# A change to a kernel

A Trainium2 kernel in raw Bass. Each change is traced through the code before it is run; then its result is given, and at the end why.

## The inputs

The reference program's inputs, by name, type and shape:

~~~text
x: float32 [6250, 128]
src: int32 [100000]
dst: int32 [100000]
L0_gnn_W: float32 [128, 128]
L0_gnn_att_src: float32 [8, 16]
L0_gnn_att_dst: float32 [8, 16]
L0_gnn_bias: float32 [128]
L0_gnn_bn_gamma: float32 [128]
L0_gnn_bn_beta: float32 [128]
L1_gnn_W: float32 [128, 128]
L1_gnn_b: float32 [128]
L1_gnn_gamma: float32 [128]
L1_gnn_beta: float32 [128]
L2_gnn_W_pre: float32 [256, 128]
L2_gnn_b_pre: float32 [128]
L2_gnn_W_post: float32 [1664, 128]
L2_gnn_b_post: float32 [128]
L2_gnn_W_lin: float32 [128, 128]
L2_gnn_b_lin: float32 [128]
L2_gnn_gamma: float32 [128]
L2_gnn_beta: float32 [128]
L3_gnn_W_l: float32 [128, 128]
L3_gnn_b_l: float32 [128]
L3_gnn_W_r: float32 [128, 128]
L3_gnn_b_r: float32 [128]
L3_gnn_att: float32 [128]
L3_gnn_bias: float32 [128]
~~~

## The kernel

This version passes the check below. Parts that the changes do not touch are left out, as marked.

~~~python
import concourse.bass as bass
from concourse import mybir
from contextlib import ExitStack
import math
F32, I32, BF16 = mybir.dt.float32, mybir.dt.int32, mybir.dt.bfloat16
ALU, ACT, AX = mybir.AluOpType, mybir.ActivationFunctionType, mybir.AxisListType
P = 128
D = 128
N = 6250
E = 100000
TILES = -(-N // P)
LAST = N - (TILES - 1) * P
# ... lines 13 to 15 left out
GROUP = 8
# ... lines 17 to 22 left out
HEADS, HF = 8, 16
# ... lines 24 to 38 left out
def whole_program_tensors(nc, ctx):
    g = {"retired": None}
    def sb(name, shape, dt):
        g[name] = ctx.enter_context(nc.sbuf_tensor(name, shape, dt))
# ... lines 43 to 46 left out
    sb("iota_row", [P, P], F32)
# ... lines 48 to 50 left out
    sb("loc", [P, SPAD], F32)
# ... lines 52 to 90 left out
def wait(eng, sem, value):
    if isinstance(value, int) and value <= 0:
        return
    eng.wait_ge(sem, value)
# ... lines 95 to 148 left out
def build_steps(nc, g, x, src, dst, w, H0, XPA, lo_f, hi_f):
    with ExitStack() as ctx:
        def sb(name, shape, dt):
            return ctx.enter_context(nc.sbuf_tensor(name, shape, dt))
# ... lines 153 to 168 left out
        before = sb("before", [P, IT, SPAD], BF16)
# ... lines 170 to 205 left out
        HALF = SPAD // 2
# ... lines 207 to 279 left out
        with nc.Block() as block:
# ... lines 281 to 402 left out
            def _(dve):
                V = nc.vector
                n = [0]
                def step(ins):
                    n[0] += 1
                    ins.then_inc(v_done, 1)
                def then(ins):
                    step(ins)
# ... lines 411 to 434 left out
                V.tensor_copy(g["iota_row"][:], ints[:, 0:P]).then_inc(consts, 1)
# ... lines 436 to 440 left out
                V.tensor_scalar(first_of[:], g["iota_row"][:, 0:HEADS], -float(HF), g["iota_col"][:], ALU.mult, ALU.add).then_inc(ab_done, 1)
# ... lines 442 to 459 left out
                step(ins)
# ... lines 461 to 504 left out
                step(V.scalar_tensor_tensor(key[:], ef[:, :, P:2 * P], 1.0, v2[:], ALU.add, ALU.mult))
                row_statistics(6)
                step(V.tensor_scalar(b_loc[:], locp[:], -1.0, None, ALU.add))
# ... lines 508 to 514 left out
                for k in range(IT):
# ... lines 516 to 518 left out
                    V.tensor_scalar(g["loc"][:, cols(k)], ps_c[:, k % 2, 0:P], -1.0, None, ALU.add)
                    V.tensor_copy(g["chunk_src"][:, wide], ps_c[:, k % 2, 2 * P:2 * P + wide.stop - wide.start]).then_inc(edges_taken, 1)
                dve.wait_ge(near_in, 32)
                V.tensor_tensor(carried[:], key[:, :, 0], kprev[:, :, 0], ALU.is_equal).then_inc(first_step, 1)
                dve.wait_ge(first_step, 1)
                V.scalar_tensor_tensor(carried_own[:], key[:, :, 0], 0.0, carried[:], ALU.is_gt, ALU.mult).then_inc(first_step, 1)
                V.tensor_tensor(v[:], key[:], key[:, :, 0:1].to_broadcast([P, IT, P]), ALU.is_equal).then_inc(first_step, 1)
# ... lines 526 to 531 left out
                step(V.tensor_scalar(b_start[:], v[:], -BIG, None, ALU.mult))
                then(V.tensor_tensor(v2[:], key[:], knext[:], ALU.not_equal))
                step(V.tensor_scalar(b_end[:], v2[:], -BIG, None, ALU.mult))
# ... lines 535 to 602 left out
class ResidualNorm:
    def __init__(self, nc, g, ctx, name, norm, ch, products, rows_ring, residual=True):
# ... lines 605 to 607 left out
        def sb(n, shape, dt=F32):
            return ctx.enter_context(nc.sbuf_tensor(name + n, shape, dt))
# ... lines 610 to 664 left out
        V = self.nc.vector
# ... lines 666 to 699 left out
        V = self.nc.vector
# ... lines 701 to 752 left out
def gather_step(g, pool, table, out, step, gathered):
    pool.indirect_dma_start(out=out, out_offset=None, in_=table,
                            in_offset=bass.IndirectOffsetOnAxis(ap=g["src_idx"][:, step:step + 1], axis=0)).then_inc(gathered, 16)
def onehot_rows(nodes, loc, k):
    return (nodes[:].unsqueeze(1).to_broadcast([P, GROUP, P]),
            loc[:, bass.ds(k * GROUP, GROUP)].unsqueeze(2).to_broadcast([P, GROUP, P]))
def gat_pass(nc, g, table, XPA, ACC, lo_f, hi_f):
    heads, hd, AC = HEADS, HF, ACC.shape[2]
# ... lines 761 to 764 left out
    with ExitStack() as ctx:
        def sb(n, shape, dt=F32):
            return ctx.enter_context(nc.sbuf_tensor("e_" + n, shape, dt))
        def ps(n, shape):
            return ctx.enter_context(nc.psum_tensor("e_" + n, shape, F32))
# ... lines 770 to 774 left out
        S = sb("S", [P, 2, GROUP, P])
        exact = S[:, 0].rearrange("p s n -> p (s n)")[:, 0:TILES * heads].rearrange("p (t h) -> p t h", h=heads)
# ... lines 777 to 782 left out
        RH = sb("RH", [P, 2, GROUP, AC])
# ... lines 784 to 804 left out
        OUT = ps("OUT", [P, 3, 512])
# ... lines 806 to 811 left out
        before, beyond = ET[0:ROWS, 192:193], ET[0:ROWS, 200:201]
# ... lines 813 to 833 left out
        s_done = sem("s_done")
# ... lines 835 to 856 left out
        mm_done = sem("mm_done")
# ... lines 858 to 865 left out
        with nc.Block() as block:
# ... lines 867 to 894 left out
            def _(act):
# ... lines 896 to 903 left out
                def squares(k, b, steps):
                    if steps[0] == 0:
                        nc.scalar.copy(LOC[:, b, :], g["loc"][:, bass.ds(k * GROUP, GROUP)]).then_inc(loc_in, 1)
                        wait_alone(act, loc_in, k + 1, stood)
                        wait_alone(act, s_done, k, stood)
                    for s in steps:
                        ins = nc.scalar.activation(APART[:, s, :], g["iota_row"][:], ACT.Square, bias=LOC[:, b, s:s + 1], scale=-1.0)
# ... lines 911 to 914 left out
                def weights(k, b):
                    wait_alone(act, dif_done, k + 1, stood)
                    nc.scalar.activation(RH[:, b % 2, :, D:WC], DIF[:].rearrange("p h s -> p s h"), ACT.Exp).then_inc(exp_done, 1)
                    wait_alone(act, exp_done, k + 1, stood)
                    nc.scalar.copy(weight, RH[:, b % 2, :, D:WC]).then_inc(p_done, 1)
# ... lines 920 to 924 left out
                def onehots(k, b):
                    wait_alone(act, apart_done, 2 * k + 2, stood)
                    wait_alone(act, mm_done, GROUP * (k - 1), stood)
                    nc.scalar.activation(S[:, b % 2], APART[:], ACT.Relu, bias=g["ones"][:, 0:1], scale=-1.0).then_inc(s_done, 1)
                nc.scalar.activation(ACC[:].rearrange("p t c -> p (t c)"), g["ones"][:, 0:1].to_broadcast([P, TILES * AC]), ACT.Copy,
# ... lines 930 to 934 left out
                def body(k, i, b):
# ... lines 936 to 943 left out
                    onehots(k, b)
                in_groups_of_four(act, body)
            @block.vector
            def _(dve):
# ... lines 948 to 951 left out
                V.tensor_copy(iota_rep[:], g["iota_row"][0:SRC_ROWS, :].unsqueeze(2).to_broadcast([SRC_ROWS, P, COUNTED])).then_inc(numbered, 1)
# ... lines 953 to 963 left out
                for h in range(2):
                    cols = slice(h * STEPS // 2, (h + 1) * STEPS // 2)
                    ins = V.tensor_tensor(apart[:, cols], g["loc"][0:1, cols], OUT[0:1, h, 0:STEPS // 2], ALU.not_equal)
                ins.then_inc(start, 1)
                V.tensor_scalar(others[:], OUT[:, 2, 0:GROUPS], g["iota_col"][:], None, ALU.not_equal).then_inc(start, 1)
# ... lines 969 to 1012 left out
                def differences(k, b):
# ... lines 1014 to 1016 left out
                    V.tensor_tensor(RH[:, p, :, WC:AC], stab.rearrange("p h s -> p s h"),
                                    has[:, bass.ds(k * GROUP, GROUP)].unsqueeze(2).to_broadcast([P, GROUP, heads]), ALU.mult)
                def weighted_rows(k, b, parts):
                    if parts[0] == 0:
                        dve.wait_ge(p_done, k + 1)
                    for part in parts:
                        steps = slice(part * GROUP // 4, (part + 1) * GROUP // 4)
                        V.tensor_tensor(RH[:, b % 2, steps, 0:D].rearrange("p s (h f) -> p s h f", h=heads),
# ... lines 1025 to 1039 left out
                def add(k, tiles, steps):
                    for s in steps:
                        dst = ACC[:, bass.ds(tiles[s], 1), :].rearrange("p o c -> p (o c)")
                        if s % 3 == 0:
                            dve.wait_ge(mm_done, GROUP * k + min(s + 3, GROUP))
                        dve.wait_ge(acc_done, CHANGES * k + 3 + s)
                        V.tensor_tensor(dst, dst, OUT[:, s // 3, (s % 3) * AC:(s % 3 + 1) * AC], ALU.add).then_inc(acc_done, 1)
                def sources_apart(k):
                    wait(dve, counted, k)
                    cols = bass.ds(k * COUNTED, COUNTED)
                    V.tensor_tensor(eq_lo[:], iota_rep[:], lo_f[:, cols].unsqueeze(1).to_broadcast([SRC_ROWS, P, COUNTED]), ALU.is_equal)
                    V.tensor_tensor(eq_hi[:], iota_rep[:, 0:TILES, :], hi_f[:, cols].unsqueeze(1).to_broadcast([SRC_ROWS, TILES, COUNTED]),
                                    ALU.is_equal).then_inc(told_apart, 1)
# ... lines 1053 to 1084 left out
            def _(pe):
# ... lines 1086 to 1109 left out
                    nc.tensor.transpose(SB[:, 0:ROWS], CM[:], g["eye"][0:ROWS, 0:ROWS]).then_inc(stab_done, 1)
                def spread_factors(k):
                    pe.wait_ge(fac_done, k + 1)
                    nc.tensor.matmul(factors, fac[:].to_broadcast([ROWS, P]), eye_rows[:, :, 0],
                                     start=True, stop=True).then_inc(factors_done, 1)
                def sums(k, b, steps):
                    if steps[0] == 0:
                        pe.wait_ge(s_done, k + 1)
                    for s in steps:
                        if s % 3 == 0:
                            wait(pe, acc_done, CHANGES * (k - 1) + 3 + min(s + 3, GROUP) if not is_first(k) else 1)
                        if s % 2 == 0:
                            pe.wait_ge(rh_done, 4 * k + s // 2 + 1)
                        nc.tensor.matmul(OUT[:, s // 3, (s % 3) * AC:(s % 3 + 1) * AC], S[:, b % 2, s, :], RH[:, b % 2, s, :],
                                         start=True, stop=True).then_inc(mm_done, 1)
                for h in range(2):
                    nc.tensor.matmul(OUT[0:1, h, 0:STEPS // 2], g["eye"][:, P - 1:P], g["loc"][:, h * STEPS // 2:(h + 1) * STEPS // 2],
                                     start=True, stop=True)
                nc.tensor.matmul(OUT[:, 2, 0:GROUPS], g["ones"][0:1, :], g["loc"][0:1, 0:STEPS].rearrange("o (k s) -> o k s", s=GROUP)[:, :, 0],
                                 start=True, stop=True).then_inc(step_nodes, 1)
                def count(k):
                    pe.wait_ge(told_apart, k + 1)
                    for c in range(COUNTED):
                        ins = nc.tensor.matmul(HIST[:, 0:TILES], eq_lo[:, :, c], eq_hi[:, :, c],
                                               start=(is_first(k) and c == 0), stop=(isinstance(k, int) and k == COUNTS - 1 and c == COUNTED - 1))
                    ins.then_inc(counted, 1)
                tiles = tiles_of(0)
                pe.wait_ge(split_done, 5)
                destinations(0, 0, tiles)
                tiles = tiles_of(1)
                turn_scores(0, 0)
                destinations(1, 1, tiles)
                def body(k, i, b):
                    if not (isinstance(k, int) and k >= GROUPS - 2):
                        tiles = tiles_of(k + 2)
                    ends_of_steps(k)
                    if not is_first(k):
                        sums(k - 1, b + 1, range(0, 2))
                    states_to_steps(k)
                    if not is_first(k):
                        sums(k - 1, b + 1, range(2, 4))
                    turn_maxima(k)
                    if not is_first(k):
                        sums(k - 1, b + 1, range(4, GROUP))
                    spread_factors(k)
                    if not is_first(k) and not no_count(k - 1):
                        count(k - 1)
                    if not is_last(k):
                        turn_scores(k + 1, b + 1)
                    if not (isinstance(k, int) and k >= GROUPS - 2):
                        destinations(k + 2, b, tiles)
                in_groups_of_four(pe, body)
                sums(GROUPS - 1, GROUPS - 1, range(GROUP))
        sem.retire()
        for b in range(4):
            g["rows_gathered"][b] += 16 * GROUP * (GROUPS // 4)
def gatv2_pass(nc, g, table, minus_xr, ACC, att):
    AC = D + 1
    HALF = GROUP // 2
    with ExitStack() as ctx:
        def sb(n, shape, dt=F32):
            return ctx.enter_context(nc.sbuf_tensor("v_" + n, shape, dt))
        sem = Semaphores(nc, g, "v_")
        G = sb("G", [P, 4, GROUP, AC + 1])
        XR = sb("XR", [P, TILES, 3, D], BF16)
        LR = sb("LR", [P, 2, SLOTS], BF16)
        ST = sb("ST", [P, 2, SLOTS], BF16)
        SQ = sb("SQ", [P, SLOTS], BF16)
        MS = sb("MS", [GROUP, 2, P], BF16)
        ME = sb("ME", [GROUP, 2, P], BF16)
# ... lines 1180 to 1186 stand in the diff
        R = sb("R", [P, 2, GROUP])
        others = sb("others", [P, SPAD])
        whole = sb("whole", [1, SPAD], BF16)
        att_of = sb("att_of", [D, 1])
        state = sb("state", [1, 4 * GROUP + 1])
        running = sb("running", [GROUP, P])
        own = sb("own", [GROUP, P])
        CM = sb("CM", [GROUP, P])
        DIF = sb("DIF", [GROUP, P])
        PR = sb("PR", [GROUP, P])
        drop = sb("drop", [GROUP, 1])
        fac = sb("fac", [GROUP, 1])
        OUT = ctx.enter_context(nc.psum_tensor("v_OUT", [P, 3, 512], F32))
        GT = ctx.enter_context(nc.psum_tensor("v_GT", [P, SLOTS], F32))
        NX = ctx.enter_context(nc.psum_tensor("v_NX", [P, HALF * P], F32))
        NODES = ctx.enter_context(nc.psum_tensor("v_NODES", [P, 512], F32))
        ROWS = ctx.enter_context(nc.psum_tensor("v_ROWS", [P, 512], F32))
        nodes = NODES[:, 0:P]
        weights, factors = NX[:, 0:GROUP], NX[:, GROUP:2 * GROUP]
        scores, columns = ROWS[0:GROUP, 0:P], ROWS[:, P:P + GROUP]
        last_row, before = ROWS[0:1, 160:160 + GROUP], ROWS[0:GROUP, 192:193]
        gathered = g["gathered"]
        base = g["rows_gathered"][:]
        locrow_in = [sem(f"locrow_in{c}") for c in range(2)]
        masks_in = [sem(f"masks_in{c}") for c in range(2)]
        whole_in = sem("whole_in")
        step_nodes = sem("step_nodes")
        start = sem("start")
        split_step = sem("split_step")
        stood = sem("stood")
        st_done = sem("st_done")
        sq_done = sem("sq_done")
        nx_done = sem("nx_done")
        nxs_done = sem("nxs_done")
        gt_done = sem("gt_done")
        lz_done = sem("lz_done")
        columns_done = sem("columns_done")
        cols_in = sem("cols_in")
        sc_done = sem("sc_done")
        running_done = sem("running_done")
        own_done = sem("own_done")
        last_done = sem("last_done")
        state_done = sem("state_done")
        wrapped = sem("wrapped")
        before_done = sem("before_done")
        cm_done = sem("cm_done")
        drop_done = sem("drop_done")
        dif_done = sem("dif_done")
        fac_done = sem("fac_done")
        pr_done = sem("pr_done")
        r_done = sem("r_done")
        weights_done = sem("weights_done")
        pw_done = sem("pw_done")
        rh_done = sem("rh_done")
        s_done = sem("s_done")
        mm_done = sem("mm_done")
        acc_done = sem("acc_done")
        PARTS = 7
        per = TILES // PARTS
        def half(h):
            return slice(h * HALF * P, (h + 1) * HALF * P)
        with nc.Block() as block:
            @block.gpsimd
            def _(pool):
                pool.memset(G[:, :, :, 0:1], 1.0).then_inc(start, 1)
                for k in range(GROUPS):
                    b = k % 4
# ... lines 1254 to 1259 stand in the diff
                sp.dma_start(whole[:], g["row_first"].rearrange("(s e) -> e s", e=P)[P - 1:P, :],
                             allow_slow_non_contiguous=True).then_inc(whole_in, 16)
                def body(k, i, b):
                    c = b % 2
                    wait(sp, st_done, k - 1)
                    sp.dma_start(LR[:, c, :], g["row_loc"][bass.ds(k * SLOTS, SLOTS)].partition_broadcast(P)).then_inc(locrow_in[c], 16)
                    wait(sp, drop_done, k - 1)
                    for t, row in ((MS, "row_start"), (ME, "row_end"), (MF, "row_first")):
                        sp.dma_start(t[:, c, :], g[row][bass.ds(k * SLOTS, SLOTS)].rearrange("(s e) -> s e", e=P)).then_inc(masks_in[c], 16)
                in_groups_of_four(sp, body)
            @block.scalar
            def _(act):
                for j in range(PARTS):
                    tiles = slice(j * per, (j + 1) * per)
                    nc.scalar.copy(XR[:, tiles, 0, :], minus_xr[:, tiles, :]).then_inc(split_step, 1)
                    act.wait_ge(acc_done, j + 1)
                    nc.scalar.copy(XR[:, tiles, 1, :], minus_xr[:, tiles, :]).then_inc(split_step, 1)
                def node_slots(k, i, b):
                    c = b % 2
                    wait_alone(act, locrow_in[c], 16 * (2 * i + b // 2 + 1), stood)
                    if not isinstance(k, int) or k > 0:
                        wait_alone(act, st_done, k, stood)
                    nc.scalar.activation(SQ[:], LR[:, c, :], ACT.Square, bias=g["iota_col"][:], scale=-1.0).then_inc(sq_done, 1)
                    wait_alone(act, sq_done, k + 1, stood)
                    wait_alone(act, nx_done, 2 * (k - 1), stood)
                    nc.scalar.activation(ST[:, c, :], SQ[:], ACT.Relu, bias=g["ones"][:, 0:1], scale=-1.0).then_inc(st_done, 1)
                def destinations(k, h):
                    wait_alone(act, nx_done, 2 * k + h + 1, stood)
                    wait_alone(act, lz_done, 2 * (k - 1) + h + 1, stood)
                    nc.scalar.copy(NXS[:, half(h)], NX[:]).then_inc(nxs_done, 1)
                def exponentials(k):
                    wait_alone(act, drop_done, k + 1, stood)
                    nc.scalar.activation(fac[:], drop[:], ACT.Exp).then_inc(fac_done, 1)
                    wait_alone(act, dif_done, k + 1, stood)
                    nc.scalar.activation(PR[:], DIF[:], ACT.Exp).then_inc(pr_done, 1)
                def weighted_rows(k, b):
                    wait_alone(act, r_done, k, stood)
                    wait_alone(act, weights_done, k + 1, stood)
                    nc.scalar.copy(PW[:], NX[:, 0:2 * GROUP]).then_inc(pw_done, 1)
                    wait_alone(act, pw_done, k + 1, stood)
                    for s in range(GROUP):
                        wait_alone(act, mm_done, GROUP * (k - 1) + s + 1, stood)
                        nc.scalar.activation(RH[:, s, :], G[:, b, s, 0:AC], ACT.Copy, scale=PW[:, s:s + 1]).then_inc(rh_done, 1)
                node_slots(0, 0, 0)
                node_slots(1, 0, 1)
                destinations(0, 0)
                destinations(0, 1)
                destinations(1, 0)
                def body(k, i, b):
                    if not is_last(k):
                        destinations(k + 1, 1)
                    if not (isinstance(k, int) and k >= GROUPS - 2):
                        node_slots(k + 2, i + (b + 2) // 4, (b + 2) % 4)
                    exponentials(k)
                    weighted_rows(k, b)
                    if not (isinstance(k, int) and k >= GROUPS - 2):
                        destinations(k + 2, 0)
                in_groups_of_four(act, body)
            @block.vector
            def _(dve):
                V = nc.vector
                V.memset(state[:, 0:1], -BIG).then_inc(start, 1)
                V.tensor_copy(nodes, g["iota_row"][:]).then_inc(start, 1)
                V.tensor_scalar(att_of[:], att, 1.0 - SLOPE, None, ALU.mult).then_inc(start, 1)
                for j in range(PARTS):
                    tiles = slice(j * per, (j + 1) * per)
                    dve.wait_ge(split_step, 2 * j + 1)
                    V.tensor_tensor(minus_xr[:, tiles, :], minus_xr[:, tiles, :], XR[:, tiles, 0, :], ALU.subtract).then_inc(acc_done, 1)
                    dve.wait_ge(split_step, 2 * j + 2)
                    ins = V.tensor_tensor(XR[:, tiles, 2, :], minus_xr[:, tiles, :], XR[:, tiles, 1, :], ALU.subtract)
                ins.then_inc(start, 1)
                V.memset(ACC[:], 0.0).then_inc(acc_done, 1)
                dve.wait_ge(step_nodes, 1)
                for h in range(2):
                    ins = V.tensor_scalar(others[:, h * SPAD // 2:(h + 1) * SPAD // 2], OUT[:, h, 0:SPAD // 2], g["iota_col"][:], None,
                                          ALU.not_equal)
                ins.then_inc(start, 1)
                dve.wait_ge(whole_in, 16)
                dve.wait_ge(start, 6)
                def larger(k, h):
                    dve.wait_ge(nxs_done, 2 * k + h + 1)
                    dve.wait_ge(gt_done, 2 * k + h + 1)
                    wait(dve, columns_done, k)
                    V.tensor_tensor(LZ[:, half(h)], GT[:, half(h)], NXS[:, half(h)], ALU.max).then_inc(lz_done, 1)
                def maxima_in_steps(k, i, b):
                    c = b % 2
                    dve.wait_ge(masks_in[c], 48 * (2 * i + b // 2 + 1))
                    dve.wait_ge(sc_done, k + 1)
                    V.tensor_tensor_scan(out=running[:], data0=MS[:, c, :], data1=scores, initial=-BIG,
                                         op0=ALU.add, op1=ALU.max).then_inc(running_done, 1)
# ... lines 1350 to 1358 stand in the diff
                    if not is_first(k):
                        dve.wait_ge(state_done, k)
                    if b == 0 and not is_first(k):
                        V.tensor_copy(state[:, 0:1], state[:, 4 * GROUP:4 * GROUP + 1]).then_inc(wrapped, 1)
                        dve.wait_ge(wrapped, i)
                    V.tensor_tensor_scan(out=state[:, lo + 1:lo + 1 + GROUP], data0=whole[:, bass.ds(k * GROUP, GROUP)], data1=last_row,
                                         initial=state[:, lo:lo + 1], op0=ALU.add, op1=ALU.max).then_inc(state_done, 1)
                def maxima(k, b):
                    c = b % 2
                    dve.wait_ge(before_done, k + 1)
                    dve.wait_ge(own_done, k + 1)
                    V.scalar_tensor_tensor(CM[:], MF[:, c, :], before, own[:], ALU.add, ALU.max).then_inc(cm_done, 1)
                    dve.wait_ge(cm_done, k + 1)
                    V.scalar_tensor_tensor(drop[:], MF[:, c, 0:1], before, CM[:, 0:1], ALU.add, ALU.subtract).then_inc(drop_done, 1)
                    V.tensor_tensor(DIF[:], scores, CM[:], ALU.subtract).then_inc(dif_done, 1)
                def columns_out(k, b):
                    dve.wait_ge(columns_done, k + 1)
                    V.tensor_tensor(cols[:], columns, G[:, b, :, D + 1], ALU.add).then_inc(cols_in, 1)
                def factors_of_nodes(k, b):
                    dve.wait_ge(pw_done, k + 1)
                    V.tensor_tensor(R[:, b % 2, :], PW[:, GROUP:2 * GROUP], others[:, bass.ds(k * GROUP, GROUP)], ALU.max).then_inc(r_done, 1)
                def tiles_of(k):
                    return load_tiles(nc, mybir.EngineType.DVE, g["tile_row"], k * GROUP, GROUP)
                def add(k, b, tiles, steps):
                    if steps[0] == 0:
                        dve.wait_ge(r_done, k + 1)
                    for s in steps:
                        dst = ACC[:, bass.ds(tiles[s], 1), :].rearrange("p o c -> p (o c)")
                        if s % 3 == 0 or s == steps[0]:
                            dve.wait_ge(mm_done, GROUP * k + min(3 * (s // 3) + 3, GROUP))
                        dve.wait_ge(acc_done, PARTS + 1 + GROUP * k + s)
                        V.scalar_tensor_tensor(dst, dst, R[:, b % 2, s:s + 1], OUT[:, s // 3, (s % 3) * AC:(s % 3 + 1) * AC],
                                               ALU.mult, ALU.add).then_inc(acc_done, 1)
                larger(0, 0)
                larger(0, 1)
                columns_out(0, 0)
                def body(k, i, b):
                    if not is_first(k):
                        tiles = tiles_of(k - 1)
                    maxima_in_steps(k, i, b)
# ... lines 1399 to 1405 stand in the diff
                    if not is_last(k):
                        larger(k + 1, 1)
                    if not is_first(k):
                        add(k - 1, b + 1, tiles, range(3, 6))
                    factors_of_nodes(k, b)
                    if not is_first(k):
                        add(k - 1, b + 1, tiles, range(6, GROUP))
                    if not is_last(k):
                        columns_out(k + 1, (b + 1) % 4)
                in_groups_of_four(dve, body)
                add(GROUPS - 1, GROUPS - 1, tiles_of(GROUPS - 1), range(GROUP))
                dve.wait_ge(acc_done, PARTS + 1 + GROUP * GROUPS)
            @block.tensor
            def _(pe):
                def tiles_of(k):
                    return load_tiles(nc, mybir.EngineType.PE, g["tile_row"], k * GROUP, GROUP)
                def destinations(k, b, tiles, h):
                    if h == 0:
                        pe.wait_ge(st_done, k + 1)
                        wait(pe, pw_done, k - 1)
                    wait(pe, nxs_done, 2 * k + h)
                    for s in range(HALF):
                        step = h * HALF + s
                        for part in range(3):
                            ins = nc.tensor.matmul(NX[:, s * P:(s + 1) * P],
                                                   XR[:, bass.ds(tiles[step], 1), part, :].rearrange("p o d -> p (o d)"),
                                                   ST[:, b % 2, step * P:(step + 1) * P], start=(part == 0), stop=(part == 2))
                    ins.then_inc(nx_done, 1)
                def turn(k, i, b, h):
                    if h == 0:
                        pe.wait_ge(gathered[b], base[b] + 16 * GROUP * (i + 1))
                    wait(pe, lz_done, 2 * (k - 1) + h + 1)
                    for s in range(h * HALF, (h + 1) * HALF):
                        ins = nc.tensor.transpose(GT[:, s * P:(s + 1) * P], G[:, b, s, 1:D + 1], g["eye"][:])
                    ins.then_inc(gt_done, 1)
                def edge_scores(k):
                    pe.wait_ge(lz_done, 2 * k + 2)
                    wait(pe, dif_done, k)
                    for s in range(GROUP):
                        ins = nc.tensor.matmul(columns[:, s:s + 1], LZ[:, s * P:(s + 1) * P], att_of[:], start=True, stop=True)
                    ins.then_inc(columns_done, 1)
                def step_scores(k):
                    wait_alone(pe, cols_in, k + 1, stood)
                    nc.tensor.transpose(scores, cols[:], g["eye"][:]).then_inc(sc_done, 1)
                def last_of_steps(k):
                    wait_alone(pe, running_done, k + 1, stood)
                    nc.tensor.transpose(last_row, running[:, P - 1:P], g["eye"][0:GROUP, 0:GROUP]).then_inc(last_done, 1)
                def before_steps(k, b):
                    wait_alone(pe, state_done, k + 1, stood)
                    nc.tensor.transpose(before, state[:, GROUP * b:GROUP * (b + 1)], g["eye"][0:1, 0:1]).then_inc(before_done, 1)
                def turn_weights(k):
                    if not is_last(k):
                        pe.wait_ge(nxs_done, 2 * k + 4)
                    pe.wait_ge(fac_done, k + 1)
                    nc.tensor.matmul(factors, fac[:].to_broadcast([GROUP, P]), g["eye"][0:GROUP, 0:GROUP], start=True, stop=True)
                    wait_alone(pe, pr_done, k + 1, stood)
# ... lines 1462 to 1473 stand in the diff
                                           start=True, stop=True)
                ins.then_inc(step_nodes, 1)
                tiles = tiles_of(0)
                pe.wait_ge(start, 6)
                for h in range(2):
                    destinations(0, 0, tiles, h)
                    turn(0, 0, 0, h)
                edge_scores(0)
                tiles = tiles_of(1)
                destinations(1, 1, tiles, 0)
                turn(1, 0, 1, 0)
                def body(k, i, b):
                    nxt, then = (k + 1, i + (b + 1) // 4, (b + 1) % 4), (k + 2, i + (b + 2) // 4, (b + 2) % 4)
                    if not is_last(k):
                        tiles = tiles_of(k + 1)
                    step_scores(k)
                    if not is_first(k):
                        sums(k - 1, b + 1, range(0, 3))
                    last_of_steps(k)
                    if not is_last(k):
                        destinations(k + 1, b + 1, tiles, 1)
                        turn(*nxt, 1)
                    before_steps(k, b)
                    if not is_first(k):
                        sums(k - 1, b + 1, range(3, GROUP))
                    if not (isinstance(k, int) and k >= GROUPS - 2):
                        tiles = tiles_of(k + 2)
                        turn(*then, 0)
                    turn_weights(k)
                    if not is_last(k):
                        edge_scores(k + 1)
                    if not (isinstance(k, int) and k >= GROUPS - 2):
                        destinations(k + 2, b, tiles, 0)
                in_groups_of_four(pe, body)
                sums(GROUPS - 1, GROUPS - 1, range(GROUP))
        sem.retire()
        for b in range(4):
            g["rows_gathered"][b] += 16 * GROUP * (GROUPS // 4)
def sum_pass(nc, g, table, ACC, w):
    name = "s_"
    AC = D + 1
    PER = 3
    LAG = -(-(TILES - 1) // GROUP)
    with ExitStack() as ctx:
        sem = Semaphores(nc, g, name)
        G = ctx.enter_context(nc.sbuf_tensor(name + "G", [P, RING * GROUP, AC], F32))
        S = ctx.enter_context(nc.sbuf_tensor(name + "S", [P, 2, GROUP, P], F32))
        OUT = ctx.enter_context(nc.psum_tensor(name + "OUT", [P, 2, 3, 512], F32))
        NODES = ctx.enter_context(nc.psum_tensor(name + "NODES", [P, P], F32))
        FUSED = ctx.enter_context(nc.psum_tensor(name + "FUSED", [P, 512], F32))
        WL = ctx.enter_context(nc.sbuf_tensor(name + "WL", [P, D], F32))
        WT = ctx.enter_context(nc.sbuf_tensor(name + "WT", [P, 4, P], F32))
        b_post = ctx.enter_context(nc.sbuf_tensor(name + "b_post", [P, 1], F32))
        b_lin = ctx.enter_context(nc.sbuf_tensor(name + "b_lin", [P, 1], F32))
        b_l = ctx.enter_context(nc.sbuf_tensor(name + "b_l", [P, 1], F32))
        BATCHES = -(-PNA_PARTS // 4)
        picked = g["picked"]
        weights_in = sem("weights_in")
        w_turned = sem("w_turned")
        wt_in = sem("wt_in")
        w_product = sem("w_product")
        w_done = sem("w_done")
        arrived = sem("arrived")
        stood = sem("p_stood")
        start = sem("start")
        nodes_in = sem("nodes_in")
        s_done = sem("s_done")
        mm_done = sem("mm_done")
        acc_done = sem("acc_done")
        def batch(q):
            return range(4 * q, min(4 * (q + 1), PNA_PARTS))
        with nc.Block() as block:
            @block.gpsimd
            def _(pool):
                for j in range(PICKS):
                    wait(pool, picked[j % 4], 16 * GROUP * (j // 4))
                    wait(pool, mm_done, j - RING + LAG + 1 if j >= RING else 0)
                    for c in range(j * GROUP, (j + 1) * GROUP):
                        pool.indirect_dma_start(out=G[:, c % (RING * GROUP), 0:D], out_offset=None, in_=table[:, :],
                                                in_offset=bass.IndirectOffsetOnAxis(ap=g["chunk_src"][:, c:c + 1], axis=0)).then_inc(picked[j % 4], 16)
            @block.scalar
            def _(act):
                for tile, weight in ((WL[:], w["L2_gnn_W_lin"]), (b_post[:], w["L2_gnn_b_post"].unsqueeze(1)),
                                     (b_lin[:], w["L2_gnn_b_lin"].unsqueeze(1)), (b_l[:], w["L3_gnn_b_l"].unsqueeze(1))):
                    act.dma_start(tile, weight).then_inc(weights_in, 16)
                for q in range(BATCHES):
                    width = len(batch(q))
                    turned = width + (1 if q == BATCHES - 1 else 0)
                    act.wait_ge(w_turned, q + 1)
                    nc.scalar.copy(WT[:, 0:turned, :], FUSED[:, 0:turned * P].rearrange("p (u n) -> p u n", n=P)).then_inc(wt_in, 1)
                    act.wait_ge(w_product, q + 1)
                    if q == BATCHES - 1:
                        nc.scalar.activation(g["W3"][:, D:D + 1], FUSED[:, 4 * P - 3:4 * P - 2], ACT.Copy, scale=SLOPE)
                        nc.scalar.activation(g["b3"][:, D:D + 1], FUSED[:, 4 * P - 2:4 * P - 1], ACT.Copy, scale=SLOPE)
                        nc.scalar.activation(g["b_fused"][:], FUSED[:, 4 * P - 1:4 * P], ACT.Identity, bias=b_lin[:])
                    nc.scalar.copy(g["WF"][:, batch(q).start:batch(q).stop, :], FUSED[:, 0:width * D].rearrange("p (u d) -> p u d", d=D)).then_inc(w_done, 1)
                act.wait_ge(w_done, BATCHES)
# ... lines 1571 to 1582 left out
            def _(dve):
                V = nc.vector
                def add(k, b):
                    tiles = load_tiles(nc, mybir.EngineType.DVE, g["tile_row"], k * GROUP, GROUP)
                    dve.wait_ge(mm_done, k + 1)
                    for s, t in enumerate(tiles):
                        dst = ACC[:, bass.ds(t, 1), :].rearrange("p o c -> p (o c)")
                        dve.wait_ge(acc_done, k * GROUP + 1 + s)
                        V.tensor_tensor(dst, dst, OUT[:, b, s // PER, (s % PER) * AC:(s % PER + 1) * AC],
                                        ALU.add).then_inc(acc_done, 1)
                V.memset(G[:, :, D:AC], 1.0).then_inc(start, 1)
                V.memset(ACC[:], 0.0).then_inc(acc_done, 1)
                V.tensor_copy(NODES[:], g["iota_row"][:]).then_inc(nodes_in, 1)
                dve.wait_ge(nodes_in, 1)
                def body(k, i, b):
                    wait(dve, mm_done, k - 1)
                    V.tensor_tensor(S[:, b], *onehot_rows(NODES, g["loc"], k), ALU.is_equal).then_inc(s_done, 1)
# ... lines 1600 to 1605 left out
            def _(pe):
# ... lines 1607 to 1623 left out
                def body(k, i, b):
                    slots = load_slots(nc, mybir.EngineType.PE, g, k * GROUP)
                    wait(pe, acc_done, 1 + GROUP * (k - 1) if not isinstance(k, int) or k >= 2 else 0)
                    pe.wait_ge(s_done, k + 1)
                    pe.wait_ge(arrived, k + 1)
                    for s, slot in enumerate(slots):
                        ins = nc.tensor.matmul(OUT[:, b, s // PER, (s % PER) * AC:(s % PER + 1) * AC], S[:, b, s, :],
                                               G[:, bass.ds(slot, 1), :].rearrange("p o c -> p (o c)"), start=True, stop=True)
                    ins.then_inc(mm_done, 1)
                in_groups_of_two(pe, body)
        sem.retire()
def moments_pass(nc, g, table, extremes, ACC):
# ... lines 1636 to 1638 left out
    with ExitStack() as ctx:
        def sb(n, shape, dt=F32):
            return ctx.enter_context(nc.sbuf_tensor(name + n, shape, dt))
# ... lines 1642 to 1644 left out
        S = sb("S", [P, 2, GROUP, P])
# ... lines 1646 to 1654 left out
        OUT = ctx.enter_context(nc.psum_tensor(name + "OUT", [P, 3, 512], F32))
# ... lines 1656 to 1680 left out
        s_done = sem("s_done")
# ... lines 1682 to 1686 left out
        with nc.Block() as block:
# ... lines 1688 to 1718 left out
            def _(act):
# ... lines 1720 to 1733 left out
                def onehots(k, b):
                    nc.scalar.copy(LOC[:, b % 2, :], g["loc"][:, bass.ds(k * GROUP, GROUP)]).then_inc(loc_in, 1)
                    wait_alone(act, loc_in, k + 1, stood)
                    wait_alone(act, s_done, k, stood)
                    for s in range(GROUP):
                        ins = nc.scalar.activation(APART[:, s, :], g["iota_row"][:], ACT.Square, bias=LOC[:, b % 2, s:s + 1], scale=-1.0)
                    ins.then_inc(apart_done, 1)
                    wait_alone(act, apart_done, k + 1, stood)
                    wait_alone(act, pair_done, PAIRS * (k - 1), stood)
                    nc.scalar.activation(S[:, b % 2], APART[:], ACT.Relu, bias=g["ones"][:, 0:1], scale=-1.0).then_inc(s_done, 1)
                def body(k, i, b):
                    onehots(k, b)
# ... lines 1746 to 1755 left out
            def _(dve):
# ... lines 1757 to 1759 left out
                def add(k, tiles, pairs):
                    for q in pairs:
                        dve.wait_ge(pair_done, PAIRS * k + q + 1)
                        for s in (2 * q, 2 * q + 1):
                            dst = ACC[:, bass.ds(tiles[s], 1), :].rearrange("p o c -> p (o c)")
                            dve.wait_ge(acc_done, k * GROUP + s + 1)
                            V.tensor_tensor(dst, dst, OUT[:, q % 3, (s % 2) * 2 * D:(s % 2 + 1) * 2 * D], ALU.add).then_inc(acc_done, 1)
# ... lines 1767 to 1770 left out
                def rows_of_ends():
                    c = Count(dve, indexed, 0)
                    V.tensor_copy(all_ones[:], g["ones"][:])
                    V.tensor_scalar(not_later[:], g["iota_row"][:], g["iota_col"][:], None, ALU.is_ge)
# ... lines 1775 to 1811 left out
            def _(pe):
# ... lines 1813 to 1826 left out
                def sums(k, b, pairs):
                    c = b % 2
                    if pairs[0] == 0:
                        pe.wait_ge(s_done, k + 1)
                        pe.wait_ge(sq_done, k + 1)
                    for q in pairs:
                        if q == 3:
                            pe.wait_ge(acc_done, 1 + GROUP * k + 2)
                        elif q == 0:
                            pe.wait_ge(acc_done, 1 + GROUP * k if not is_first(k) else 1)
                        for s in (2 * q, 2 * q + 1):
                            lo = (s % 2) * 2 * D
                            nc.tensor.matmul(OUT[:, q % 3, lo:lo + D], S[:, c, s, :], G[:, b, s, :], start=True, stop=True)
                            ins = nc.tensor.matmul(OUT[:, q % 3, lo + D:lo + 2 * D], S[:, c, s, :], SQ[:, c, s, :], start=True, stop=True)
                        ins.then_inc(pair_done, 1)
                def body(k, i, b):
                    if not is_first(k):
                        sums(k - 1, (b - 1) % Q, range(0, 3))
# ... lines 1845 to 1848 left out
                    if not is_first(k):
                        sums(k - 1, (b - 1) % Q, range(3, PAIRS))
# ... lines 1851 to 1859 left out
                sums(GROUPS - 1, Q - 1, range(PAIRS))
# ... lines 1861 to 1863 left out
def gat_to_gcn(nc, g, ACC, XPA, H0):
    with ExitStack() as ctx:
        def sb(n, shape):
            return ctx.enter_context(nc.sbuf_tensor("f0_" + n, shape, F32))
# ... lines 1868 to 1966 left out
def gcn_to_pna(nc, g, ACC):
    with ExitStack() as ctx:
        def sb(n, shape, dt=F32):
            return ctx.enter_context(nc.sbuf_tensor("f1_" + n, shape, dt))
# ... lines 1971 to 2087 left out
def pna_to_gatv2(nc, g, ACC, XR):
# ... lines 2089 to 2092 left out
    with ExitStack() as ctx:
        def sb(n, shape, dt=F32):
            return ctx.enter_context(nc.sbuf_tensor("f2_" + n, shape, dt))
# ... lines 2096 to 2336 left out
def layer_gat(nc, g, w):
    with ExitStack() as ctx:
# ... lines 2339 to 2344 left out
        ACC = ctx.enter_context(nc.sbuf_tensor("ACC0", [P, TILES, D + 2 * HEADS], F32))
        gat_pass(nc, g, g["tab0"], XPA, ACC, lo_f, hi_f)
        gat_to_gcn(nc, g, ACC, XPA, H0)
def layer_gcn(nc, g, w):
    with ExitStack() as ctx:
        ACC = ctx.enter_context(nc.sbuf_tensor("ACC1", [P, TILES, D + 1], F32))
        sum_pass(nc, g, g["tab1"], ACC, w)
        gcn_to_pna(nc, g, ACC)
def layer_pna(nc, g, XR):
    with ExitStack() as ctx:
        ACC = ctx.enter_context(nc.sbuf_tensor("ACC2", [P, TILES, 2 * D], F32))
        moments_pass(nc, g, g["tab2"], g["ends2"], ACC)
        pna_to_gatv2(nc, g, ACC, XR)
def layer_gatv2(nc, g, XR, out):
    with ExitStack() as ctx:
        sem = Semaphores(nc, g, "z_")
        ACC = ctx.enter_context(nc.sbuf_tensor("ACC3", [P, TILES, D + 1], F32))
# ... lines 2362 to 2404 left out
def gnn_kernel(nc, w, out):
    with ExitStack() as ctx:
# ... lines 2407 to 2409 left out
        with nc.sbuf_tensor("XR3n", [P, TILES, D], F32) as XR:
# ... lines 2411 to 2430 left out
~~~

## The check

Each version is built for the chip and then run in the instruction-level simulator with its race detector on. The run must end, and the outputs must be finite and agree with the reference within bounds. A version can fail by a data race, a semaphore race, a deadlock, NaN or inf, wrong values, a read of memory that it has not written, or a refusal by the build. The simulator fills memory that was never written with NaN and refuses most reads of bytes that still belong to an earlier tile.

## Change 1, to the kernel above

~~~diff
--- before.py
+++ after.py
@@ -1180,7 +1180,7 @@
         MF = sb("MF", [GROUP, 2, P], BF16)
         NXS = sb("NXS", [P, SLOTS])
         LZ = sb("LZ", [P, SLOTS])
-        S = sb("S", [P, 2, GROUP, P])
+        S = sb("S", [P, 4, GROUP, P])
         RH = sb("RH", [P, GROUP, AC])
         PW = sb("PW", [P, 2 * GROUP])
         cols = sb("cols", [P, GROUP])
@@ -1254,6 +1254,11 @@
                     wait(pool, rh_done, GROUP * (k - 3))
                     for s in range(GROUP):
                         gather_step(g, pool, table[:, :], G[:, b, s, 1:AC + 1], k * GROUP + s, gathered[b])
+                        if s == 0:
+                            wait(pool, mm_done, GROUP * (k - 3))
+                        step = k * GROUP + s
+                        pool.tensor_scalar(S[:, b, s, :], g["iota_row"][:], g["loc"][:, step:step + 1], None,
+                                           ALU.is_equal).then_inc(s_done, 1)
             @block.sync
             def _(sp):
                 clear_retired(g, sp)
@@ -1350,9 +1355,6 @@
                     dve.wait_ge(running_done, k + 1)
                     V.tensor_tensor_scan(out=own[:, ::-1], data0=ME[:, c, ::-1], data1=running[:, ::-1], initial=-BIG,
                                          op0=ALU.add, op1=ALU.max).then_inc(own_done, 1)
-                def onehots(k, b):
-                    wait(dve, mm_done, GROUP * (k - 1))
-                    V.tensor_tensor(S[:, b % 2], *onehot_rows(nodes, g["loc"], k), ALU.is_equal).then_inc(s_done, 1)
                 def over_steps(k, i, b):
                     dve.wait_ge(last_done, k + 1)
                     lo = GROUP * b
@@ -1399,7 +1401,6 @@
                     if not is_last(k):
                         larger(k + 1, 0)
                     over_steps(k, i, b)
-                    onehots(k, b)
                     maxima(k, b)
                     if not is_first(k):
                         add(k - 1, b + 1, tiles, range(0, 3))
@@ -1462,12 +1463,12 @@
                     nc.tensor.transpose(weights, PR[:], g["eye"][0:GROUP, 0:GROUP]).then_inc(weights_done, 1)
                 def sums(k, b, steps):
                     if steps[0] == 0:
-                        pe.wait_ge(s_done, k + 1)
+                        pe.wait_ge(s_done, GROUP * (k + 1))
                     for s in steps:
                         if s % 3 == 0:
                             wait(pe, acc_done, PARTS + 1 + GROUP * (k - 1) + min(s + 3, GROUP) if not is_first(k) else PARTS + 1)
                         pe.wait_ge(rh_done, GROUP * k + s + 1)
-                        nc.tensor.matmul(OUT[:, s // 3, (s % 3) * AC:(s % 3 + 1) * AC], S[:, b % 2, s, :], RH[:, s, :],
+                        nc.tensor.matmul(OUT[:, s // 3, (s % 3) * AC:(s % 3 + 1) * AC], S[:, b % 4, s, :], RH[:, s, :],
                                          start=True, stop=True).then_inc(mm_done, 1)
                 for h in range(2):
                     ins = nc.tensor.matmul(OUT[:, h, 0:SPAD // 2], g["ones"][0:1, :], g["loc"][0:1, h * SPAD // 2:(h + 1) * SPAD // 2],
~~~

### Trace

**Step 1. The hunks in order.**
- `S` grows from `[P, 2, GROUP, P]` to `[P, 4, GROUP, P]` in F32, from 8192 to 16384 bytes per partition.
- The Pool loop gains, after each gather, a `tensor_scalar` that writes `S[:, b, s, :]` from `g["iota_row"]` and one column of `g["loc"]`. It increments `s_done` per step. A wait on `mm_done` is placed at s == 0.
- The Vector helper `onehots` goes, with its `mm_done` wait and its single `s_done` increment per group.
- The call `onehots(k, b)` goes from the Vector body.
- PE's `sums` waits for `s_done` at `GROUP * (k + 1)`, and the matmul's stationary operand becomes `S[:, b % 4, s, :]`.

**Step 2. Space.** The growth is 8192 bytes per partition. The whole-program tensors are mostly left out, so no total can be formed. Nothing printed shows it exceeding the partition.

**Step 3. Are the new Pool operands legal?** The output is SBUF F32. The input `g["iota_row"]` is SBUF, `[P, P]` F32. The scalar `g["loc"][:, step:step + 1]` is a `[P, 1]` F32 SBUF column. The removed form read `nodes`, a PSUM tensor, which Pool may not touch; the new line uses the SBUF row instead, so PSUM is avoided. Both sources are whole-program tensors written by Vector in `build_steps`, a finished block earlier in the program. The loop is a Python `range(GROUPS)`, so `step` is an integer. Legality closes.

**Step 4. Do the semaphore counts balance?** Pool adds 8 per group: after group 0, `s_done` is 8; after group 1, 16; after group k, 8(k + 1). PE waits for 8(k + 1) in `sums(k, ...)`, so sums of group 0 wait for 8 and of group 5 for 48. Only Pool increments it in this pass, now that `onehots` is gone. The count matches its own group.

**Step 5. Can Pool overwrite a slot too early, judged by its own wait?** For k = 4, slot 0, it waits for `mm_done` at 8 × (4 − 3) = 8, which is the end of group 0's eight matmuls. For k = 9, slot 1, it waits for 48, the end of group 5. For k of 3 or less the wait is skipped, which is right because four slots are fresh. This is a correct guard provided that PE reads group j from slot j mod 4.

**Step 6. Can the new wait lock up?** Pool at group 4 waits for sums of group 0, which PE runs in body(1). PE before that point needs gathers up to group 2, from `turn(*then, 0)` in body(0). Pool issues groups 0 to 3 without this wait. In general, Pool's group k waits for sums(k − 4) in body(k − 3), while PE first needs group k's gather in body(k − 2). The order is consistent, and no cycle appears.

**Step 7. Does PE read group j from slot j mod 4?** The callers are `sums(k - 1, b + 1, range(0, 3))` and `sums(k - 1, b + 1, range(3, GROUP))`. In the body, b is k mod 4: `lo = GROUP * b` indexes a state row of 4 × 8 + 1, and `columns_out(k + 1, (b + 1) % 4)` indexes G's four slots. The argument `b + 1` stood for k − 1 only by parity.

By hand:
- k = 1, b = 1: `sums(0, 2)` reads `S[:, 2]`. Pool put group 0 in `S[:, 0]`.
- k = 2, b = 2: `sums(1, 3)` reads `S[:, 3]`; group 1 is in slot 1.
- k = 3, b = 3: `sums(2, 4)` reads `S[:, 0]`; group 2 is in slot 2.
- k = 4, b = 0: `sums(3, 1)` reads `S[:, 1]`; group 3 is in slot 3.

The read is two slots away every time inside the body. Only the tail, `sums(GROUPS - 1, GROUPS - 1, range(GROUP))`, takes the slot of its own group.

**Step 8. Is the misread at least ordered after the write of what it reads?** At k = 1, PE reads `S[:, 2, s, :]`, which Pool writes in its group 2, at `s_done` 17 to 24. PE has waited only for 8. One other path exists: body(0) runs `turn(2, 0, 2, 0)`, which waits `gathered[b]` at `base[b] + 16 * GROUP * (i + 1)`, all eight gathers of group 2. Pool issues the `tensor_scalar` of steps 0 to 6 before the gather of step 7, so those seven may count as issued earlier. This is issue order, however, and the Trainium skill's GPSIMD engine reference says that consecutive Pool instructions are no barrier between the Q7 cores.

Step 7 has no cover at all. Its `tensor_scalar` comes after its own gather in Pool's stream, so the gather's completion says nothing about it. PE's next wait on a gather, `turn(*then, 0)` for group 3, stands after `sums(k - 1, b + 1, range(3, GROUP))` in body(1).

**Step 9. Does any other wait order `S[:, 2, 7]`?** Within `sums(0, ...)`, `acc_done` comes from Vector and `rh_done` from Scalar. For group 0's rows, Scalar follows `weights_done`, `pw_done` and `mm_done`; none carries a later Pool event. Vector no longer touches `S` or `s_done`. In the other direction, Pool's group 2 has no `mm_done` wait, since 8 × (2 − 3) is negative. The write of `S[:, 2, 7]` by Pool and its read by PE are therefore unordered both ways.

**Step 10. A middle trip.** For group 10, PE in body(11), b = 3, reads slot 0, where Pool writes group 12 after `mm_done` reaches 72, that is after group 8. Group 10's read is not covered by that wait either. The pattern repeats for almost every group.

**Step 11. What would the values be?** Where the write has landed, group 0's rows would be summed with group 2's one-hots, so edges would be added to wrong nodes. If Pool lagged at step 7, the slot could still hold unwritten bytes on the first trip. Near the end, at k = GROUPS − 1 with b = 3, slot 0 holds an older group, so wrong sums remain there too.

**Step 12. Weighing.** Legality, counts, Pool's slot guard and the progress order hold. The fault is `S[:, b % 4, s, :]` fed with `b + 1`: a parity alias used modulo four. It gives wrong sums on every schedule, but those show only at the final comparison. The unordered pair on `S[:, 2, 7]` is met in body(1), whatever the timing, and a detector that goes by ordering should report it during the run. An unwritten read needs Pool to lag, which its prefetch makes unlikely. The forecast is a data race between Pool and PE on `S`, with wrong values behind it.

Verdict before the run: it fails with a data race (chance of passing: 2 in 100).

### Result

The version failed with a data race.

~~~text
RaceCondition: Single-core race (core 0)
READ(v_S) without proper synchronization with prior op WRITE(v_S) which is Pool instruction #2710, but this READ is only synchronized with Pool instructions through #2692.
Prior Instruction I-25615 :  PL TensorScalarPtr out=[dt.float32@v_S_set+2048:[[4096, 128], [1, 128]]] in=[dt.float32@iota_row_set:[[128, 128], [1, 128]], dt.float32@loc_set+16:[[896, 128], [1, 1]]] op0=AluOpType.is_equal reverse0=False op1=AluOpType.bypass reverse1=False apply_transpose=False is_tensor_scalar_addr=False is_scalar_tensor_tensor=False is_tensor_tensor_scan=False negate_second_output=False  update:S[v_s_done]++1
Current Instruction I-32041 :  PE Matmult wait:S[v_rh_done]>=1 out=[dt.float32@v_OUT_set:[[1536, 128], [1, 129]]] in=[dt.float32@v_RH_set:[[1032, 128], [1, 129]], dt.float32@v_S_set+2048:[[4096, 128], [1, 128]]] start_tensor_calc=True stop_tensor_calc=True tile_size=(128, 128) tile_position=(0, 0)  update:S[v_mm_done]++1
~~~

## Trying a fix

Step 7 found it: `sums(0, 2)` in body(1) reads slot 2. The message's `v_S_set+2048` is that slot at step 0, and `loc_set+16` is step 0 of group 2. Pool #2710 wrote it; PE is ordered only through #2692, which fits `s_done` 8. So step 8's issue order did not cover steps 0 to 6.

~~~diff
--- before.py
+++ after.py
@@ -1490,5 +1490,5 @@
                     step_scores(k)
                     if not is_first(k):
-                        sums(k - 1, b + 1, range(0, 3))
+                        sums(k - 1, b - 1, range(0, 3))
                     last_of_steps(k)
                     if not is_last(k):
@@ -1497,5 +1497,5 @@
                     before_steps(k, b)
                     if not is_first(k):
-                        sums(k - 1, b + 1, range(3, GROUP))
+                        sums(k - 1, b - 1, range(3, GROUP))
                     if not (isinstance(k, int) and k >= GROUPS - 2):
                         tiles = tiles_of(k + 2)
~~~

With `b - 1`, `b % 4` in `sums` gives slots 0, 1, 2, 3 for groups 0 to 3, since -1 modulo 4 is 3; the tail already matches. The wait for `s_done` at 8(k + 1) then covers the slot read, and Pool's `mm_done` wait covers its reuse. No count or space changes. `R` still goes by parity. The remaining risk is a hidden fault of the Pool compare or of its semaphore, against left-out helpers. Chance of passing: 88 in 100.

The patched version passed the check.

The pass confirms that slot and group now agree in both `sums` calls of the body, so the existing waits on `s_done` and `mm_done` suffice. The patch cures the fault and gives up no part of the change; the tail call needed no mending. The two edited lines were only run together, so neither is proven alone, and the patched version was not run on a chip.

## Why change 1 failed

The rule, from the message: a read must be synchronized with the engine instruction that wrote its bytes. A wait on group 2's gathers earned no credit for its one-hots.

In the kernel before the change, `S` had two slots, and `b + 1` and `k - 1` agree modulo 2. A chip would be harmed too: by the code, edges are summed with another group's one-hots, even if timing happened to be kind.

The trace in hindsight. Step 12 expects the detector to report the pair on `S[:, 2, 7]`. That pair is unordered too, but the pair reported is the one on `S[:, 2, 0]`, which PE reads first. Step 8's guess that steps 0 to 6 "may count as issued earlier" through the gather wait is refuted by the message for step 0. Steps 1 to 6 stand in the same relation to that wait, though the message does not name them.

Step 9 says that for group 0 Scalar follows "`weights_done`, `pw_done` and `mm_done`"; the `mm_done` value is `GROUP * (k - 1) + s + 1`, at most 0 there, so it orders nothing.

The wrong sums of step 11, a second effect of the same index, were not shown by a run of their own, since the race ended the failing one. The patched version reads each group's own slot and agrees with the reference.

To carry over. When a buffer's slot count is raised, recompute the slot at every caller for the first trips, since an argument such as `b + 1` may stand for `k - 1` only modulo the old count. Do not let a wait on a later gather stand for completion of the Pool compute instructions issued before it.
